# A change to a kernel

A Trainium2 kernel in raw Bass. Each change is traced through the code before it is run; then its result is given, and at the end why.

## The inputs

From the reference program:

~~~python
kernel_name = 'mk_adj_resnorm_d1_adj_r2_20b569'
_drawn_inputs = setup_inputs
def setup_inputs(seed: int=0):
    np.random.seed(seed)
    _w = jnp.asarray
    def _rec_inputs():
        import jax
        import jax.numpy as jnp
        _gk = jax.random.key(seed)
        x = 0.0002141 + 1 * jax.random.normal(jax.random.fold_in(_gk, 1), (8192, 128), jnp.float32)
        _a = jax.random.bernoulli(jax.random.fold_in(_gk, 2), 0.000976562, (8192, 8192))
        _a = jnp.logical_or(_a, jnp.swapaxes(_a, -1, -2))
        _a = jnp.logical_or(_a, jnp.eye(8192, dtype=bool))
        adj = _a.astype(jnp.int32)
        return (x, adj)
    x, adj = _rec_inputs()
    def _L0_gnn_setup():
        import jax, jax.numpy as jnp
        import numpy as np
        N, IN_DIM, OUT_DIM, K = (3072, 128, 32, 4)
        NEG_SLOPE = 0.2
        key = jax.random.key(seed)
        k1, k2, k3, k4 = jax.random.split(key, 4)
        h = jax.random.normal(k1, (N, IN_DIM), dtype=jnp.float32)
        adj = jax.random.randint(k2, (N, N), 0, 2, dtype=jnp.int32)
        W = jax.random.normal(k3, (OUT_DIM * K, IN_DIM), dtype=jnp.float32) * (1.414 / np.sqrt(IN_DIM))
        a = jax.random.normal(k4, (K, 2 * OUT_DIM), dtype=jnp.float32) * (1.414 / np.sqrt(OUT_DIM))
        return {'h': h, 'adj': adj, 'W': W, 'a': a}
    _L0_gnn_all = _L0_gnn_setup()
    _L0_gnn_in = {k: v for k, v in _L0_gnn_all.items() if k in ('W', 'a')}
    del _L0_gnn_all
    return {'x': x, 'adj': adj, 'L0_gnn_W': _L0_gnn_in['W'], 'L0_gnn_a': _L0_gnn_in['a']}
def setup_inputs(seed=0):
    import zlib
    import numpy as np
    out = dict(_drawn_inputs(seed))
    spreads = {}
    factors = {}
    for name, (base, spread) in spreads.items():
        noise = np.random.default_rng([zlib.crc32(name.encode()), seed]).standard_normal(out[name].shape)
        drawn = base * np.exp(spread * noise) if base else spread * noise
        out[name] = jnp.asarray(drawn.astype(out[name].dtype))
    for name, factor in factors.items():
        out[name] = (out[name] * factor).astype(out[name].dtype)
    return out
~~~

## The kernel

This version passes the check below.

~~~python
from contextlib import ExitStack
import concourse.bass as bass
from concourse import mybir
def gat_layernorm(nc, x, adj, W, a, out):
    fp32, bf16, fp16, i32 = mybir.dt.float32, mybir.dt.bfloat16, mybir.dt.float16, mybir.dt.int32
    ALU = mybir.AluOpType
    ACT = mybir.ActivationFunctionType
    AX = mybir.AxisListType
    P = 128
    N, D_IN = x.shape
    HEADS, D_OUT = a.shape[0], a.shape[1] // 2
    D_ALL = HEADS * D_OUT
    SLOPE, EPS = 0.2, 1e-5
    STEEP = 2.0 ** 40
    EXPONENT_BITS = 0x7F800000
    TINY = 1e-37
    IB = 4
    ROWS = IB * P
    GROUPS = N // ROWS
    JB = N // P
    TJ = 4
    TILES = JB // TJ
    OCT = 2 * TJ
    OCTS = JB // OCT
    XT = N // ROWS
    NM = 4
    HC = D_OUT + 1
    BP, FP = 3, 2
    BC, FC = BP * HC, FP * HC
    CH = BC + FC
    CHUNKS = IB * HEADS
    PER_BANK = 512 // CH
    BANKS = -(-CHUNKS // PER_BANK)
    USED = PER_BANK * CH
    ACT_HEADS = 3
    PC = D_ALL + 2 * HEADS
    ctx = ExitStack()
    with ctx:
        def sb(name, shape, dt):
            return ctx.enter_context(nc.sbuf_tensor(name, shape, dt))
        def sem(name):
            return ctx.enter_context(nc.semaphore(name))
        G_words = sb("G", [P, JB, HEADS * BC], bf16)
        G = G_words[:, :, :].rearrange("p j (h s c) -> p j h s c", h=HEADS, s=BP)
        F = sb("F", [P, JB, HEADS, FP, HC], fp16)
        M = sb("M", [P, JB, HEADS, FP, HC], fp16)
        s_all = sb("s_all", [P, 2, HEADS, ROWS], fp32)
        adj_t = sb("adj_t", [P, 2, IB, TJ * P], i32)
        conv = sb("conv", [P, 2, IB, TJ * P], bf16)
        mask = sb("mask", [P, NM, ROWS], bf16)
        step = sb("step", [P, 2, ACT_HEADS, ROWS], bf16)
        T = sb("T", [P, 2, HEADS, ROWS], bf16)
        xr = sb("xr", [P, 2, IB, D_IN], fp32)
        res, y = xr[:, 0], xr[:, 1]
        T_words = T[:, :, :, :].rearrange("p n h r -> p (n h r)").bitcast(fp32)
        w_sb, identf, proj = T_words[:, 0:D_IN], T_words[:, D_IN:D_IN + P], T_words[:, D_IN + P:D_IN + P + PC]
        a_blk = sb("a_blk", [P, 2 * HEADS], fp32)
        identb = sb("identb", [P, P], bf16)
        zeros = sb("zeros", [P, 2], bf16)
        d_act = sb("d_act", [P, OCT, ACT_HEADS], fp32)
        d_dve = sb("d_dve", [P, OCT, HEADS - ACT_HEADS], fp32)
        s_row = step[0:HEADS].rearrange("p n h r -> p (n h r)").bitcast(fp32)[:, 0:2 * ROWS].rearrange("p (n r) -> p n r", n=2)
        sd = sb("sd", [P, JB, 2 * HEADS], fp32)
        d_steep, d_neg = sd[:, :, 0:HEADS], sd[:, :, HEADS:2 * HEADS]
        Bv, Fv = (s_all[:, 1, h, 0:JB * HEADS].rearrange("p (j h) -> p j h", h=HEADS) for h in range(2))
        alpha = sb("alpha", [P, JB, HEADS], fp32)
        beta = sb("beta", [P, JB, HEADS], fp32)
        d_part = sb("d_part", [P, HEADS], fp32)
        d_max = sb("d_max", [P, HEADS], fp32)
        wh_part = sb("wh_part", [P, 2 * XT], fp32)
        wh_big = sb("wh_big", [P, 2], fp32)
        sigma = sb("sigma", [P, 2], fp32)
        late = sb("late", [P, CHUNKS * CH], fp32)
        wide = late[:, 0:2 * TJ * HEADS * 2 * HC].rearrange("p (n t h k c) -> p n t h k c", n=2, t=TJ, h=HEADS, k=2)
        xT = late[:, 0:2 * ROWS].rearrange("p (n r) -> p n r", n=2)
        acc_sb = late[:, :].rearrange("p (k c) -> p k c", c=CH)
        rden = sb("rden", [P, IB, HEADS], fp32)
        stats = sb("stats", [P, IB, 6], fp32)
        mv = sb("mv", [P, IB, 2], fp32)
        rstd = sb("rstd", [P, IB], fp32)
        eps_t = sb("eps_t", [P, 1], fp32)
        half_t = sb("half_t", [P, IB], fp32)
        Wh = G_words[:, :, :].bitcast(fp32)[:, :, 0:D_ALL]
        bank = [ctx.enter_context(nc.psum_tensor(f"bank{n}", [P, 512], fp32)) for n in range(8)]
        acc, tr, sp = bank[0:BANKS], bank[BANKS:8], bank[BANKS - 2:BANKS]
        trb = [t[:, :].bitcast(bf16) for t in tr]
        sT = nc.dram_tensor("sT_scratch", [HEADS, N], fp32, kind="Internal").ap()
        x_v = x.rearrange("(t b p) f -> t p b f", b=IB, p=P)
        o_v = out.rearrange("(t b p) f -> t p b f", b=IB, p=P)
        adj_v = adj.rearrange("(g b p) (c n) -> g c p b n", b=IB, p=P, n=TJ * P)
        sT_v = sT.rearrange("h (t n) -> t h n", n=ROWS)
        consts_set = sem("consts_set")
        w_loaded = sem("w_loaded")
        x_loaded = [sem(f"x_loaded{n}") for n in range(2)]
        xT_psum = sem("xT_psum")
        xT_copied = sem("xT_copied")
        wT_psum = sem("wT_psum")
        proj_set = sem("proj_set")
        wh_psum = sem("wh_psum")
        wh_copied = sem("wh_copied")
        s_copied = sem("s_copied")
        s_stored = sem("s_stored")
        s_loaded = [sem(f"s_loaded{n}") for n in range(2)]
        d_part_set = sem("d_part_set")
        d_max_set = sem("d_max_set")
        args_set = sem("args_set")
        exps_set = sem("exps_set")
        wide_set = sem("wide_set")
        part_set = sem("part_set")
        f_set = sem("f_set")
        m_set = sem("m_set")
        rest1_set = sem("rest1_set")
        rest2_set = sem("rest2_set")
        adj_loaded = [sem(f"adj_loaded{n}") for n in range(2)]
        converted = sem("converted")
        begun = sem("begun")
        transposed = sem("transposed")
        mask_set = sem("mask_set")
        step_set = sem("step_set")
        d_act_set = sem("d_act_set")
        d_dve_set = sem("d_dve_set")
        T_dve = sem("T_dve")
        T_act = sem("T_act")
        early_done = sem("early_done")
        block_done = sem("block_done")
        acc_done = sem("acc_done")
        acc_dve = sem("acc_dve")
        acc_act = sem("acc_act")
        res_loaded = sem("res_loaded")
        var_set = sem("var_set")
        rstd_set = sem("rstd_set")
        y_set = sem("y_set")
        stored = sem("stored")
        dve_chain = sem("dve_chain")
        def chunks_of(b):
            return min(PER_BANK, CHUNKS - b * PER_BANK)
        def counts(eng, q, n):
            return [q + k + 1 if isinstance(q, int) else eng.snap(q + k + 1) for k in range(n)]
        block = ctx.enter_context(nc.Block())
        LEAD = 2
        def done(n):
            return n + LEAD
        def freed(n):
            return done(n - 1)
        @block.sync
        def _(sync):
            sync.sem_inc(stored, 16 * LEAD)
            sync.sem_inc(s_stored, 16 * LEAD)
            sync.dma_start(w_sb, W[:, :]).then_inc(w_loaded, 16)
            sync.wait_ge(consts_set, 1)
            for h in range(HEADS):
                for side in range(2):
                    sync.dma_start(a_blk[h * D_OUT:(h + 1) * D_OUT, side * HEADS + h:side * HEADS + h + 1],
                                   a[h:h + 1, side * D_OUT:(side + 1) * D_OUT].rearrange("o n -> n o")
                                   ).then_inc(w_loaded, 16)
            def x_tile(t, n, waits):
                if waits:
                    sync.wait_ge(xT_psum, t - 1)
                sync.dma_start(xr[:, n], x_v[t]).then_inc(x_loaded[n], 16)
            def s_store(t, n):
                sync.wait_ge(s_copied, done(t + 1))
                sync.dma_start(sT_v[t], s_row[:, n]).then_inc(s_stored, 16)
            x_tile(0, 0, False)
            x_tile(1, 1, False)
            def adj_tile(g, c, t, n):
                sync.wait_ge(converted, freed(t))
                sync.dma_start(adj_t[:, n], adj_v[g, c]).then_inc(adj_loaded[n], 16)
            with sync.Fori(0, XT // 2 - 1) as u:
                t = 2 * u
                for n in range(2):
                    x_tile(t + n + 2, n, True)
                    s_store(t + n, n)
            for n in range(2):
                s_store(XT - 2 + n, n)
            sync.wait_ge(s_stored, 16 * done(XT))
            def load_s(g, n):
                src = sT_v[g].unsqueeze(0).to_broadcast([P, HEADS, ROWS])
                sync.dma_start(s_all[:, n], src).then_inc(s_loaded[n], 16)
            load_s(0, 0)
            def tiles(g, lo, hi):
                with sync.Fori(lo // 2, hi // 2) as u:
                    c = 2 * u
                    for n in range(2):
                        adj_tile(g, c + n, g * TILES + c + n, n)
            def group(g, n, first=False, last=False):
                tiles(g, 0, TILES // 2)
                if not first:
                    sync.wait_ge(y_set, done(g))
                    sync.dma_start(o_v[g - 1], y).then_inc(stored, 16)
                else:
                    sync.wait_ge(part_set, done(3 * (JB // TJ)))
                if not last:
                    load_s(g + 1, 1 - n)
                sync.dma_start(res, x_v[g]).then_inc(res_loaded, 16)
                tiles(g, TILES // 2, TILES)
            group(0, 0, first=True)
            with sync.Fori(0, GROUPS // 2 - 1) as u:
                g = 2 * u + 1
                group(g, 1)
                group(g + 1, 0)
            group(GROUPS - 1, 1, last=True)
            sync.wait_ge(y_set, done(GROUPS))
            sync.dma_start(o_v[GROUPS - 1], y).then_inc(stored, 16)
            sync.wait_ge(stored, 16 * done(GROUPS))
        @block.gpsimd
        def _(pool):
            pool.sem_inc(converted, LEAD)
            nc.gpsimd.memset(a_blk[:, :], 0.0)
            nc.gpsimd.memset(zeros[:, :], 0.0)
            nc.gpsimd.memset(eps_t[:, :], EPS)
            nc.gpsimd.memset(half_t[:, :], -0.5)
            nc.gpsimd.memset(identb[:, :], 0.0)
            nc.gpsimd.memset(identf, 0.0).then_inc(consts_set, 1)
            pool.wait_ge(consts_set, 1)
            nc.gpsimd.affine_select(out=identb[:, :], in_=identb[:, :], compare_op=ALU.not_equal, fill=1.0,
                                    base=0, pattern=[[-1, P]], channel_multiplier=1).then_inc(consts_set, 1)
            nc.gpsimd.affine_select(out=identf, in_=identf, compare_op=ALU.not_equal, fill=1.0,
                                    base=0, pattern=[[-1, P]], channel_multiplier=1).then_inc(consts_set, 1)
            pool.wait_ge(d_part_set, 1)
            nc.gpsimd.partition_all_reduce(d_max[:, :], d_part[:, :], P, bass.bass_isa.ReduceOp.max).then_inc(d_max_set, 1)
            pool.wait_ge(d_part_set, 2)
            nc.gpsimd.partition_all_reduce(wh_big[:, 1:2], wh_big[:, 0:1], P, bass.bass_isa.ReduceOp.max).then_inc(d_max_set, 1)
            with pool.Fori(0, JB // TJ // 2) as u:
                m = 2 * u
                for n in range(2):
                    pool.wait_ge(part_set, done(3 * m + n + 3))
                    nc.gpsimd.tensor_tensor(wide[:, n, :, :, 0], wide[:, n, :, :, 0], G[:, bass.ds((m + n) * TJ, TJ), :, 1, :],
                                            ALU.subtract).then_inc(rest2_set, 1)
            def convert(t, n, pair, first=False):
                pool.wait_ge(adj_loaded[n], 16 * pair + 16)
                if not first:
                    pool.wait_ge(transposed, (t - 1) * TJ)
                pool.sem_inc(begun, 1)
                nc.gpsimd.tensor_copy(conv[:, n], adj_t[:, n]).then_inc(converted, 1)
            def pairs(g, lo, hi):
                with pool.Fori(lo, hi) as c:
                    for n in range(2):
                        pair = g * (TILES // 2) + c
                        convert(2 * pair + n, n, pair)
            for n in range(2):
                convert(n, n, 0, first=True)
            def inverse_deviation(g):
                pool.wait_ge(var_set, g + 1)
                nc.gpsimd.tensor_tensor(rstd[:, :], mv[:, :, 1], half_t[:, :], ALU.pow).then_inc(rstd_set, 1)
            pairs(0, 1, TILES // 2)
            with pool.Fori(1, GROUPS) as g:
                pairs(g, 0, 2)
                inverse_deviation(g - 1)
                pairs(g, 2, TILES // 2)
            inverse_deviation(GROUPS - 1)
        @block.scalar
        def _(act):
            for ready in (step_set, part_set, xT_copied, s_copied, acc_act):
                act.sem_inc(ready, LEAD)
            act.wait_ge(wT_psum, 1)
            nc.scalar.copy(proj, sp[0][:, 0:PC]).then_inc(proj_set, 1)
            with act.Fori(0, XT // 2) as u:
                t = 2 * u
                for n in range(2):
                    act.wait_ge(xT_psum, t + n + 1)
                    if n == 0:
                        act.wait_ge(wh_psum, done(t))
                    nc.scalar.copy(xT[:, n], tr[n][:, :]).then_inc(xT_copied, 1)
                for n in range(2):
                    act.wait_ge(wh_psum, done(t + n + 1))
                    act.wait_ge(s_stored, 16 * done(t))
                    nc.scalar.copy(s_row[:, n], sp[n][0:HEADS, :]).then_inc(s_copied, 1)
            act.wait_ge(args_set, 1)
            nc.scalar.activation(Bv[:, :, :], Bv[:, :, :], ACT.Exp)
            nc.scalar.activation(Fv[:, :, :], Fv[:, :, :], ACT.Exp, scale=SLOPE)
            nc.scalar.activation(alpha[:, :, :], alpha[:, :, :], ACT.Exp)
            nc.scalar.activation(beta[:, :, :], beta[:, :, :], ACT.Exp).then_inc(exps_set, 1)
            with act.Fori(0, JB // TJ // 2) as u:
                m = 2 * u
                for part, ready in ((0, wide_set), (1, rest1_set), (2, rest2_set)):
                    for n in range(2):
                        act.wait_ge(ready, m + n + 1)
                        blk = bass.ds((m + n) * TJ, TJ)
                        last = nc.scalar.copy(G[:, blk, :, part, :], wide[:, n, :, :, 0])
                        if part == 0:
                            last = nc.scalar.activation(F[:, blk, :, 0, :], wide[:, n, :, :, 1], ACT.Copy,
                                                        scale=sigma[:, 0:1])
                        last.then_inc(part_set, 1)
            def octet(g, o, n, after_first=None):
                nth = counts(act, g * JB + o * OCT, OCT)
                act.wait_ge(step_set, nth[0] + (LEAD - 1))
                nc.scalar.copy(d_act[:, :, :], d_steep[:, bass.ds(o * OCT, OCT), 0:ACT_HEADS]).then_inc(d_act_set, 1)
                act.wait_ge(d_act_set, g * OCTS + o + 1)
                for k in range(OCT):
                    act.wait_ge(T_act, nth[k])
                    for h in range(ACT_HEADS):
                        last = nc.scalar.activation(step[:, k % 2, h], s_all[:, n, h], ACT.Sigmoid, scale=STEEP,
                                                    bias=d_act[:, k, h:h + 1])
                    last.then_inc(step_set, 1)
                    if k == 0 and after_first is not None:
                        take_sums(after_first)
            def take_sums(g):
                act.wait_ge(acc_done, g + 1)
                act.wait_ge(y_set, done(g))
                for b in range(BANKS // 2, BANKS):
                    n_ch = chunks_of(b)
                    nc.scalar.copy(late[:, b * USED:b * USED + n_ch * CH], acc[b][:, 0:n_ch * CH]).then_inc(acc_act, 1)
            def group(g, n, first=False):
                act.wait_ge(s_loaded[n], 8 * (g + 2 - n))
                octet(g, 0, n, None if first else g - 1)
                with act.Fori(1, OCTS) as o:
                    octet(g, o, n)
            group(0, 0, first=True)
            with act.Fori(0, GROUPS // 2 - 1) as u:
                g = 2 * u + 1
                group(g, 1)
                group(g + 1, 0)
            group(GROUPS - 1, 1)
            take_sums(GROUPS - 1)
        @block.vector
        def _(dve):
            links = [0]
            def link(ins):
                links[0] += 1
                ins.then_inc(dve_chain, 1)
                return links[0]
            for ready in (T_act, T_dve, wh_copied, acc_dve, y_set):
                dve.sem_inc(ready, LEAD)
            with dve.Fori(0, XT // 2) as u:
                t = 2 * u
                for n in range(2):
                    dve.wait_ge(wh_psum, done(t + n + 1))
                    for half in range(2):
                        src = acc[2 * n + half][:, 0:2 * PC].rearrange("p (b c) -> p b c", b=2)
                        blk = bass.ds((t + n) * IB + 2 * half, 2)
                        nc.vector.tensor_copy(Wh[:, blk, :], src[:, :, 0:D_ALL])
                        nc.vector.tensor_reduce(wh_part[:, bass.ds(2 * (t + n) + half, 1)], src[:, :, 0:D_ALL], AX.XY,
                                                ALU.max, apply_absolute_value=True)
                        nc.vector.tensor_copy(sd[:, blk, :], src[:, :, D_ALL:PC]).then_inc(wh_copied, 1)
            dve.wait_ge(wh_copied, done(2 * XT))
            s_c, d_c = sd[:, :, 0:HEADS], sd[:, :, HEADS:2 * HEADS]
            nc.vector.tensor_reduce(d_part[:, :], d_c.rearrange("p j h -> p h j"), AX.X, ALU.max).then_inc(d_part_set, 1)
            dve.wait_ge(dve_chain, link(nc.vector.tensor_reduce(wh_big[:, 0:1], wh_part[:, :], AX.X, ALU.max)))
            nc.vector.tensor_scalar(wh_big[:, 0:1], wh_big[:, 0:1], 1.0, None, ALU.max).then_inc(d_part_set, 1)
            dve.wait_ge(d_max_set, 1)
            D_b = d_max[:, :].unsqueeze(1).to_broadcast([P, JB, HEADS])
            nc.vector.tensor_tensor(Bv[:, :, :], d_c, D_b, ALU.subtract)
            nc.vector.tensor_tensor(Fv[:, :, :], d_c, D_b, ALU.subtract)
            dve.wait_ge(dve_chain, link(nc.vector.tensor_tensor(alpha[:, :, :], s_c, D_b, ALU.add)))
            dve.wait_ge(dve_chain, link(nc.vector.scalar_tensor_tensor(
                beta[:, :, :], alpha[:, :, :], SLOPE, alpha[:, :, :], ALU.mult, ALU.max)))
            zs = late[:, 0:JB * HEADS].rearrange("p (j h) -> p j h", h=HEADS)
            dve.wait_ge(dve_chain, link(nc.vector.tensor_tensor(zs, alpha[:, :, :], beta[:, :, :], ALU.subtract)))
            dve.wait_ge(dve_chain, link(nc.vector.scalar_tensor_tensor(
                beta[:, :, :], alpha[:, :, :], SLOPE, beta[:, :, :], ALU.mult, ALU.subtract)))
            dve.wait_ge(dve_chain, link(nc.vector.tensor_scalar(d_steep, d_neg, STEEP, None, ALU.mult)))
            nc.vector.tensor_scalar(d_neg, d_neg, -1.0, None, ALU.mult)
            nc.vector.tensor_copy(alpha[:, :, :], zs).then_inc(args_set, 1)
            dve.wait_ge(d_max_set, 2)
            dve.wait_ge(dve_chain, link(nc.vector.tensor_scalar(
                sigma[:, 0:1].bitcast(i32), wh_big[:, 1:2].bitcast(i32), EXPONENT_BITS, None, ALU.bitwise_and)))
            dve.wait_ge(dve_chain, link(nc.vector.tensor_scalar(sigma[:, 1:2], sigma[:, 0:1], 2.0 ** -14, None, ALU.mult)))
            dve.wait_ge(dve_chain, link(nc.vector.reciprocal(sigma[:, 0:1], sigma[:, 1:2])))
            dve.wait_ge(exps_set, 1)
            nc.vector.tensor_scalar(beta[:, :, :], beta[:, :, :], sigma[:, 1:2], -1.0, ALU.mult, ALU.mult)
            def weigh(m, n):
                blk = bass.ds((m + n) * TJ, TJ)
                wh = Wh[:, blk, :].rearrange("p j (h c) -> p j h c", h=HEADS)
                for k, v in enumerate((Bv, Fv)):
                    vb = v[:, blk, :]
                    nc.vector.tensor_copy(wide[:, n, :, :, k, D_OUT], vb)
                    last = nc.vector.tensor_tensor(wide[:, n, :, :, k, 0:D_OUT], wh,
                                                   vb.unsqueeze(3).to_broadcast([P, TJ, HEADS, D_OUT]), ALU.mult)
                last.then_inc(wide_set, 1)
            dve.wait_ge(args_set, 1)
            with dve.Fori(0, JB // TJ // 2) as u:
                m = 2 * u
                dve.wait_ge(part_set, done(3 * m))
                for n in range(2):
                    weigh(m, n)
                for n in range(2):
                    dve.wait_ge(part_set, done(3 * m + n + 1))
                    blk = bass.ds((m + n) * TJ, TJ)
                    for t in range(TJ):
                        last = nc.vector.scalar_tensor_tensor(
                            F[:, (m + n) * TJ + t, :, 1, :], wide[:, n, t, :, 1], sigma[:, 0:1],
                            F[:, (m + n) * TJ + t, :, 0, :], ALU.mult, ALU.subtract)
                    last.then_inc(f_set, 1)
                    nc.vector.tensor_tensor(wide[:, n, :, :, 0], wide[:, n, :, :, 0], G[:, blk, :, 0, :],
                                            ALU.subtract).then_inc(rest1_set, 1)
            dve.wait_ge(f_set, JB // TJ)
            nc.vector.tensor_scalar(M[:, :, :, :, :], F[:, :, :, :, :], -1.0, None, ALU.mult).then_inc(m_set, 1)
            def take_mask(k, nth):
                dve.wait_ge(transposed, nth)
                nc.vector.tensor_scalar(mask[:, k % NM], trb[k % 2][:, 0:ROWS], 0.0, None,
                                        ALU.not_equal).then_inc(mask_set, 1)
            def octet(g, o, n, ahead=True):
                nth = counts(dve, g * JB + o * OCT, OCT + 1)
                dve.wait_ge(T_dve, nth[0] + (LEAD - 1))
                nc.vector.tensor_copy(d_dve[:, :, :], d_neg[:, bass.ds(o * OCT, OCT), ACT_HEADS:HEADS]).then_inc(d_dve_set, 1)
                dve.wait_ge(d_dve_set, g * OCTS + o + 1)
                for k in range(OCT):
                    b = k % 2
                    dve.wait_ge(mask_set, nth[k])
                    dve.wait_ge(early_done, nth[k])
                    for h in range(ACT_HEADS, HEADS):
                        last = nc.vector.scalar_tensor_tensor(
                            T[:, b, h], s_all[:, n, h], d_dve[:, k, h - ACT_HEADS:h - ACT_HEADS + 1],
                            mask[:, k % NM], ALU.is_ge, ALU.mult)
                    last.then_inc(T_dve, 1)
                    if k + 1 < OCT or ahead:
                        take_mask(k + 1, nth[k + 1])
                    dve.wait_ge(block_done, nth[k])
                    dve.wait_ge(step_set, nth[k] + LEAD)
                    nc.vector.tensor_tensor(T[:, b, 0:ACT_HEADS], step[:, b],
                                            mask[:, k % NM].unsqueeze(1).to_broadcast([P, ACT_HEADS, ROWS]),
                                            ALU.mult).then_inc(T_act, 1)
                    yield
            def finish(g):
                got = [0]
                def wait_last(ins):
                    got[0] += 1
                    ins.then_inc(dve_chain, 1)
                    dve.wait_ge(dve_chain, CHAIN0 + g * CHAIN_STEP + got[0])
                rows = bass.ds(g * IB, IB)
                def per_row(v, width):
                    return v.rearrange("p b h -> p (b h)").unsqueeze(2).to_broadcast([P, CHUNKS, width])
                top, low = acc_sb[:, :, 0:HC], acc_sb[:, :, BC:BC + HC]
                dve.wait_ge(acc_act, done((g + 1) * (BANKS - BANKS // 2)))
                dve.wait_ge(acc_dve, done((g + 1) * (BANKS // 2)))
                nc.vector.tensor_tensor(low, low, acc_sb[:, :, BC + HC:CH], ALU.add)
                wait_last(nc.vector.tensor_tensor(top, top, acc_sb[:, :, HC:2 * HC], ALU.add))
                yield
                wait_last(nc.vector.tensor_tensor(top, top, acc_sb[:, :, 2 * HC:BC], ALU.add))
                yield
                nc.vector.tensor_tensor(low, low, per_row(beta[:, rows, :], HC), ALU.mult)
                wait_last(nc.vector.tensor_tensor(top, top, per_row(alpha[:, rows, :], HC), ALU.mult))
                yield
                wait_last(nc.vector.tensor_tensor(top, top, low, ALU.add))
                yield
                wait_last(nc.vector.tensor_scalar(rden[:, :, :], top[:, :, D_OUT].rearrange("p (b h) -> p b h", h=HEADS),
                                                  TINY, None, ALU.max))
                wait_last(nc.vector.reciprocal(rden[:, :, :], rden[:, :, :]))
                dve.wait_ge(stored, 16 * done(g))
                wait_last(nc.vector.tensor_tensor(y.rearrange("p b (h c) -> p (b h) c", h=HEADS), top[:, :, 0:D_OUT],
                                                  per_row(rden[:, :, :], D_OUT), ALU.mult))
                yield
                dve.wait_ge(res_loaded, 16 * g + 16)
                wait_last(nc.vector.tensor_tensor(y, y, res, ALU.add))
                yield
                for b in range(IB):
                    last = nc.vector.bn_stats(stats[:, b], y[:, b])
                wait_last(last)
                yield
                for b in range(IB):
                    last = nc.vector.bn_aggr(mv[:, b], stats[:, b])
                wait_last(last)
                nc.vector.tensor_scalar(mv[:, :, 1], mv[:, :, 1], EPS, None, ALU.add).then_inc(var_set, 1)
                yield
                yield
                dve.wait_ge(rstd_set, g + 1)
                for b in range(IB):
                    last = nc.vector.tensor_scalar(y[:, b], y[:, b], mv[:, b, 0:1], rstd[:, b:b + 1],
                                                   ALU.subtract, ALU.mult)
                last.then_inc(y_set, 1)
            CHAIN0, CHAIN_STEP = links[0], 10
            def take_sums(g):
                dve.wait_ge(acc_done, g + 1)
                for b in range(BANKS // 2):
                    nc.vector.tensor_copy(late[:, b * USED:(b + 1) * USED], acc[b][:, 0:USED]).then_inc(acc_dve, 1)
            def group(g, n, first=False, last=False):
                dve.wait_ge(s_loaded[n], 8 * (g + 2 - n))
                steps = octet(g, 0, n)
                next(steps)
                if first:
                    for _ in steps:
                        pass
                else:
                    take_sums(g - 1)
                    closing = finish(g - 1)
                    for steps in (steps, octet(g, 1, n)):
                        for _ in steps:
                            next(closing, None)
                    for _ in closing:
                        pass
                with dve.Fori(1 if first else 2, OCTS - last) as o:
                    for _ in octet(g, o, n):
                        pass
                if last:
                    for _ in octet(g, OCTS - 1, n, ahead=False):
                        pass
            take_mask(0, 1)
            group(0, 0, first=True)
            with dve.Fori(0, GROUPS // 2 - 1) as u:
                g = 2 * u + 1
                group(g, 1)
                group(g + 1, 0)
            group(GROUPS - 1, 1, last=True)
            take_sums(GROUPS - 1)
            for _ in finish(GROUPS - 1):
                pass
        @block.tensor
        def _(pe):
            for ready in (early_done, block_done, wh_psum):
                pe.sem_inc(ready, LEAD)
            pe.wait_ge(consts_set, 3)
            pe.wait_ge(w_loaded, 16 * (1 + 2 * HEADS))
            nc.tensor.transpose(sp[0][:, 0:P], w_sb, identf)
            nc.tensor.matmul(sp[0][:, P:PC], w_sb, a_blk[:, :], start=True, stop=True).then_inc(wT_psum, 1)
            pe.wait_ge(proj_set, 1)
            with pe.Fori(0, XT // 2) as u:
                t = 2 * u
                for n in range(2):
                    pe.wait_ge(x_loaded[n], 8 * t + 16)
                    pe.wait_ge(xT_copied, done(t))
                    for b in range(IB):
                        last = nc.tensor.transpose(tr[n][:, b * P:(b + 1) * P], xr[:, n, b], identf)
                    last.then_inc(xT_psum, 1)
                for n in range(2):
                    pe.wait_ge(xT_copied, done(t + n + 1))
                    if n == 0:
                        pe.wait_ge(wh_copied, done(2 * t))
                        pe.wait_ge(s_copied, done(t))
                    for b in range(IB):
                        nc.tensor.matmul(acc[2 * n + b // 2][:, (b % 2) * PC:(b % 2 + 1) * PC],
                                         xT[:, n, b * P:(b + 1) * P], proj, start=True, stop=True)
                    nc.tensor.matmul(sp[n][0:HEADS, :], proj[:, D_ALL:D_ALL + HEADS], xT[:, n],
                                     start=True, stop=True).then_inc(wh_psum, 1)
            def transpose_block(tile, k, nth=None):
                b = k % 2
                if k % TJ == 0:
                    pe.wait_ge(converted, done(tile + k // TJ + 1))
                if nth is not None:
                    pe.wait_ge(mask_set, nth[k - 2])
                for r in range(IB):
                    last = nc.tensor.transpose(trb[b][:, r * P:(r + 1) * P],
                                               conv[:, (k // TJ) % 2, r, (k % TJ) * P:(k % TJ + 1) * P], identb[:, :])
                last.then_inc(transposed, 1)
            G_flat = G_words[:, :, :].rearrange("p j c -> p (j c)")
            F_flat = F[:, :, :, :, :].rearrange("p j h s c -> p (j h s c)")
            M_flat = M[:, :, :, :, :].rearrange("p j h s c -> p (j h s c)")
            def chunk(r, h):
                n = r * HEADS + h
                return acc[n // PER_BANK], n % PER_BANK * CH
            def add_block(g_at, f_at, k, nth):
                b = k % 2
                def add(lhsT, flat, start, width, dst):
                    return nc.tensor.matmul(dst, lhsT, flat[:, bass.ds(start, width)], start=False, stop=False,
                                            skip_group_check=True)
                pe.wait_ge(mask_set, nth[k])
                for r in range(IB):
                    h = 0
                    while h < HEADS:
                        bank_h, col = chunk(r, h)
                        n = min(HEADS - h, PER_BANK - col // CH)
                        dst = bank_h[:, col:col + n * CH].rearrange("p (n c) -> p n c", c=CH)[:, :, BC:CH]
                        add(mask[:, k % NM, r * P:(r + 1) * P], M_flat, f_at + (k * HEADS + h) * FC, n * FC, dst)
                        h += n
                for heads, ready, free in ((range(ACT_HEADS, HEADS), T_dve, early_done),
                                           (range(ACT_HEADS), T_act, block_done)):
                    pe.wait_ge(ready, nth[k] + LEAD)
                    for h in heads:
                        for flat, at, width, first in ((G_flat, g_at, BC, 0), (F_flat, f_at, FC, BC)):
                            for r in range(IB):
                                bank_h, col = chunk(r, h)
                                last = add(T[:, b, h, r * P:(r + 1) * P], flat, at + (k * HEADS + h) * width, width,
                                           bank_h[:, col + first:col + first + width])
                    last.then_inc(free, 1)
            def octet(g, o, ahead):
                nth = counts(pe, g * JB + o * OCT, OCT)
                tile = g * TILES + o * (OCT // TJ)
                g_at, f_at = o * (OCT * HEADS * BC), o * (OCT * HEADS * FC)
                if not isinstance(o, int):
                    g_at, f_at = pe.snap(g_at), pe.snap(f_at)
                for k in range(OCT):
                    if k + 2 < OCT or ahead:
                        transpose_block(tile, k + 2, nth)
                    add_block(g_at, f_at, k, nth)
            def open_sums(g):
                pe.wait_ge(acc_dve, done(g * (BANKS // 2)))
                pe.wait_ge(acc_act, done(g * (BANKS - BANKS // 2)))
                for b in range(BANKS):
                    nc.tensor.matmul(acc[b][:, USED:USED + 2], identb[:, :], zeros[:, :], start=True, stop=False,
                                     skip_group_check=True)
            def close_sums():
                for b in range(BANKS):
                    last = nc.tensor.matmul(acc[b][:, USED:USED + 2], identb[:, :], zeros[:, :], start=False, stop=True,
                                            skip_group_check=True)
                last.then_inc(acc_done, 1)
            pe.wait_ge(m_set, 1)
            pe.wait_ge(part_set, done(3 * (JB // TJ)))
            pe.wait_ge(s_copied, done(XT))
            for k in range(2):
                transpose_block(0, k)
            with pe.Fori(0, GROUPS - 1) as g:
                open_sums(g)
                with pe.Fori(0, OCTS) as o:
                    octet(g, o, True)
                close_sums()
            open_sums(GROUPS - 1)
            with pe.Fori(0, OCTS - 1) as o:
                octet(GROUPS - 1, o, True)
            octet(GROUPS - 1, OCTS - 1, False)
            close_sums()
_INS = ["x", "adj", "L0_gnn_W", "L0_gnn_a"]
def kernel(**inputs):
    import numpy as np
    import concourse.bacc as bacc
    from concourse.bass_utils import run_bass_kernel_spmd
    nc = bacc.Bacc("TRN2", target_bir_lowering=False, num_devices=1)
    arrays, args = {}, []
    for name in _INS:
        v = np.ascontiguousarray(inputs[name])
        arrays[f"in_{name}"] = v
        args.append(nc.dram_tensor(f"in_{name}", v.shape, mybir.dt.from_np(v.dtype), kind="ExternalInput").ap())
    shape = inputs["x"].shape
    args.append(nc.dram_tensor("out", shape, mybir.dt.float32, kind="ExternalOutput").ap())
    gat_layernorm(nc, *args)
    r = run_bass_kernel_spmd(nc, [arrays], core_ids=[0])
    return r.results[0]["out"]
~~~

## The check

Each version is built for the chip and then run in the instruction-level simulator with its race detector on. The run must end, and the outputs must be finite and agree with the reference within bounds. A version can fail by a data race, a semaphore race, a deadlock, NaN or inf, wrong values, a read of memory that it has not written, or a refusal by the build. The simulator fills memory that was never written with NaN and refuses most reads of bytes that still belong to an earlier tile.

## Change 1, to the kernel above

~~~diff
--- before.py
+++ after.py
@@ -19,8 +19,7 @@
     GROUPS = N // ROWS
     JB = N // P
     TJ = 4
-    TILES = JB // TJ
-    OCT = 2 * TJ
+    OCT = 8
     OCTS = JB // OCT
     XT = N // ROWS
     NM = 4
@@ -32,7 +31,8 @@
     PER_BANK = 512 // CH
     BANKS = -(-CHUNKS // PER_BANK)
     USED = PER_BANK * CH
-    ACT_HEADS = 3
+    ACT_HEADS = 2
+    DVE_HEAD, POOL_HEAD = 2, 3
     PC = D_ALL + 2 * HEADS
     ctx = ExitStack()
     with ctx:
@@ -45,10 +45,10 @@
         F = sb("F", [P, JB, HEADS, FP, HC], fp16)
         M = sb("M", [P, JB, HEADS, FP, HC], fp16)
         s_all = sb("s_all", [P, 2, HEADS, ROWS], fp32)
-        adj_t = sb("adj_t", [P, 2, IB, TJ * P], i32)
-        conv = sb("conv", [P, 2, IB, TJ * P], bf16)
+        adj_t = sb("adj_t", [P, 2, IB, OCT * P], bf16)
         mask = sb("mask", [P, NM, ROWS], bf16)
         step = sb("step", [P, 2, ACT_HEADS, ROWS], bf16)
+        step_pool = sb("step_pool", [P, 2, ROWS], bf16)
         T = sb("T", [P, 2, HEADS, ROWS], bf16)
         xr = sb("xr", [P, 2, IB, D_IN], fp32)
         res, y = xr[:, 0], xr[:, 1]
@@ -58,8 +58,9 @@
         identb = sb("identb", [P, P], bf16)
         zeros = sb("zeros", [P, 2], bf16)
         d_act = sb("d_act", [P, OCT, ACT_HEADS], fp32)
-        d_dve = sb("d_dve", [P, OCT, HEADS - ACT_HEADS], fp32)
-        s_row = step[0:HEADS].rearrange("p n h r -> p (n h r)").bitcast(fp32)[:, 0:2 * ROWS].rearrange("p (n r) -> p n r", n=2)
+        d_dve = sb("d_dve", [P, OCT], fp32)
+        d_pool = sb("d_pool", [P, OCT], fp32)
+        s_row = T_words[0:HEADS, 512:512 + 2 * ROWS].rearrange("p (n r) -> p n r", n=2)
         sd = sb("sd", [P, JB, 2 * HEADS], fp32)
         d_steep, d_neg = sd[:, :, 0:HEADS], sd[:, :, HEADS:2 * HEADS]
         Bv, Fv = (s_all[:, 1, h, 0:JB * HEADS].rearrange("p (j h) -> p j h", h=HEADS) for h in range(2))
@@ -87,7 +88,7 @@
         sT = nc.dram_tensor("sT_scratch", [HEADS, N], fp32, kind="Internal").ap()
         x_v = x.rearrange("(t b p) f -> t p b f", b=IB, p=P)
         o_v = out.rearrange("(t b p) f -> t p b f", b=IB, p=P)
-        adj_v = adj.rearrange("(g b p) (c n) -> g c p b n", b=IB, p=P, n=TJ * P)
+        adj_v = adj.rearrange("(g b p) (c n) -> g c p b n", b=IB, p=P, n=OCT * P)
         sT_v = sT.rearrange("h (t n) -> t h n", n=ROWS)
         consts_set = sem("consts_set")
         w_loaded = sem("w_loaded")
@@ -112,15 +113,17 @@
         rest1_set = sem("rest1_set")
         rest2_set = sem("rest2_set")
         adj_loaded = [sem(f"adj_loaded{n}") for n in range(2)]
-        converted = sem("converted")
         begun = sem("begun")
         transposed = sem("transposed")
         mask_set = sem("mask_set")
         step_set = sem("step_set")
         d_act_set = sem("d_act_set")
         d_dve_set = sem("d_dve_set")
+        d_pool_set = sem("d_pool_set")
         T_dve = sem("T_dve")
         T_act = sem("T_act")
+        T_pool = sem("T_pool")
+        step_pool_set = sem("step_pool_set")
         early_done = sem("early_done")
         block_done = sem("block_done")
         acc_done = sem("acc_done")
@@ -162,9 +165,6 @@
                 sync.dma_start(sT_v[t], s_row[:, n]).then_inc(s_stored, 16)
             x_tile(0, 0, False)
             x_tile(1, 1, False)
-            def adj_tile(g, c, t, n):
-                sync.wait_ge(converted, freed(t))
-                sync.dma_start(adj_t[:, n], adj_v[g, c]).then_inc(adj_loaded[n], 16)
             with sync.Fori(0, XT // 2 - 1) as u:
                 t = 2 * u
                 for n in range(2):
@@ -177,13 +177,7 @@
                 src = sT_v[g].unsqueeze(0).to_broadcast([P, HEADS, ROWS])
                 sync.dma_start(s_all[:, n], src).then_inc(s_loaded[n], 16)
             load_s(0, 0)
-            def tiles(g, lo, hi):
-                with sync.Fori(lo // 2, hi // 2) as u:
-                    c = 2 * u
-                    for n in range(2):
-                        adj_tile(g, c + n, g * TILES + c + n, n)
             def group(g, n, first=False, last=False):
-                tiles(g, 0, TILES // 2)
                 if not first:
                     sync.wait_ge(y_set, done(g))
                     sync.dma_start(o_v[g - 1], y).then_inc(stored, 16)
@@ -192,7 +186,6 @@
                 if not last:
                     load_s(g + 1, 1 - n)
                 sync.dma_start(res, x_v[g]).then_inc(res_loaded, 16)
-                tiles(g, TILES // 2, TILES)
             group(0, 0, first=True)
             with sync.Fori(0, GROUPS // 2 - 1) as u:
                 g = 2 * u + 1
@@ -204,7 +197,9 @@
             sync.wait_ge(stored, 16 * done(GROUPS))
         @block.gpsimd
         def _(pool):
-            pool.sem_inc(converted, LEAD)
+            pool.sem_inc(T_pool, LEAD)
+            for n in range(2):
+                nc.gpsimd.dma_start(adj_t[:, n], adj_v[0, n]).then_inc(adj_loaded[n], 16)
             nc.gpsimd.memset(a_blk[:, :], 0.0)
             nc.gpsimd.memset(zeros[:, :], 0.0)
             nc.gpsimd.memset(eps_t[:, :], EPS)
@@ -226,27 +221,48 @@
                     pool.wait_ge(part_set, done(3 * m + n + 3))
                     nc.gpsimd.tensor_tensor(wide[:, n, :, :, 0], wide[:, n, :, :, 0], G[:, bass.ds((m + n) * TJ, TJ), :, 1, :],
                                             ALU.subtract).then_inc(rest2_set, 1)
-            def convert(t, n, pair, first=False):
-                pool.wait_ge(adj_loaded[n], 16 * pair + 16)
-                if not first:
-                    pool.wait_ge(transposed, (t - 1) * TJ)
-                pool.sem_inc(begun, 1)
-                nc.gpsimd.tensor_copy(conv[:, n], adj_t[:, n]).then_inc(converted, 1)
-            def pairs(g, lo, hi):
-                with pool.Fori(lo, hi) as c:
-                    for n in range(2):
-                        pair = g * (TILES // 2) + c
-                        convert(2 * pair + n, n, pair)
-            for n in range(2):
-                convert(n, n, 0, first=True)
+            def load_tile(g, c, t, n):
+                pool.wait_ge(transposed, (t - 1) * OCT)
+                nc.gpsimd.dma_start(adj_t[:, n], adj_v[g, c]).then_inc(adj_loaded[n], 16)
             def inverse_deviation(g):
                 pool.wait_ge(var_set, g + 1)
                 nc.gpsimd.tensor_tensor(rstd[:, :], mv[:, :, 1], half_t[:, :], ALU.pow).then_inc(rstd_set, 1)
-            pairs(0, 1, TILES // 2)
-            with pool.Fori(1, GROUPS) as g:
-                pairs(g, 0, 2)
-                inverse_deviation(g - 1)
-                pairs(g, 2, TILES // 2)
+            def octet(g, o, n, half, load=True, next_group=False, rstd_of=None):
+                if load:
+                    g_next, o_next = (g + 1, 0) if next_group else (g, o + 1)
+                    load_tile(g_next, o_next, g * OCTS + o + 1, 1 - half)
+                nth = counts(pool, g * JB + o * OCT, OCT)
+                pool.wait_ge(T_pool, nth[0] + (LEAD - 1))
+                pool.sem_inc(begun, 1)
+                nc.gpsimd.tensor_copy(d_pool[:, :], d_neg[:, bass.ds(o * OCT, OCT), POOL_HEAD]).then_inc(d_pool_set, 1)
+                pool.wait_ge(d_pool_set, g * OCTS + o + 1)
+                for k in range(OCT):
+                    pool.wait_ge(T_pool, nth[k] + (LEAD - 2))
+                    pool.sem_inc(begun, 1)
+                    nc.gpsimd.tensor_scalar(step_pool[:, k % 2], s_all[:, n, POOL_HEAD], d_pool[:, k:k + 1], None,
+                                            ALU.is_ge).then_inc(step_pool_set, 1)
+                    pool.wait_ge(step_pool_set, nth[k])
+                    pool.wait_ge(mask_set, nth[k])
+                    pool.wait_ge(early_done, nth[k])
+                    nc.gpsimd.tensor_tensor(T[:, k % 2, POOL_HEAD], step_pool[:, k % 2], mask[:, k % NM],
+                                            ALU.mult).then_inc(T_pool, 1)
+                    if k == 1 and rstd_of is not None:
+                        inverse_deviation(rstd_of)
+            def group(g, n, first=False, last=False):
+                pool.wait_ge(s_loaded[n], 8 * (g + 2 - n))
+                octet(g, 0, n, 0, load=not first)
+                octet(g, 1, n, 1, rstd_of=None if first else g - 1)
+                with pool.Fori(1, OCTS // 2 - 1) as u:
+                    for half in range(2):
+                        octet(g, 2 * u + half, n, half)
+                octet(g, OCTS - 2, n, 0)
+                octet(g, OCTS - 1, n, 1, load=not last, next_group=True)
+            group(0, 0, first=True)
+            with pool.Fori(0, GROUPS // 2 - 1) as u:
+                g = 2 * u + 1
+                group(g, 1)
+                group(g + 1, 0)
+            group(GROUPS - 1, 1, last=True)
             inverse_deviation(GROUPS - 1)
         @block.scalar
         def _(act):
@@ -392,17 +408,14 @@
             def octet(g, o, n, ahead=True):
                 nth = counts(dve, g * JB + o * OCT, OCT + 1)
                 dve.wait_ge(T_dve, nth[0] + (LEAD - 1))
-                nc.vector.tensor_copy(d_dve[:, :, :], d_neg[:, bass.ds(o * OCT, OCT), ACT_HEADS:HEADS]).then_inc(d_dve_set, 1)
+                nc.vector.tensor_copy(d_dve[:, :], d_neg[:, bass.ds(o * OCT, OCT), DVE_HEAD]).then_inc(d_dve_set, 1)
                 dve.wait_ge(d_dve_set, g * OCTS + o + 1)
                 for k in range(OCT):
                     b = k % 2
                     dve.wait_ge(mask_set, nth[k])
                     dve.wait_ge(early_done, nth[k])
-                    for h in range(ACT_HEADS, HEADS):
-                        last = nc.vector.scalar_tensor_tensor(
-                            T[:, b, h], s_all[:, n, h], d_dve[:, k, h - ACT_HEADS:h - ACT_HEADS + 1],
-                            mask[:, k % NM], ALU.is_ge, ALU.mult)
-                    last.then_inc(T_dve, 1)
+                    nc.vector.scalar_tensor_tensor(T[:, b, DVE_HEAD], s_all[:, n, DVE_HEAD], d_dve[:, k:k + 1],
+                                                   mask[:, k % NM], ALU.is_ge, ALU.mult).then_inc(T_dve, 1)
                     if k + 1 < OCT or ahead:
                         take_mask(k + 1, nth[k + 1])
                     dve.wait_ge(block_done, nth[k])
@@ -521,15 +534,16 @@
                                          xT[:, n, b * P:(b + 1) * P], proj, start=True, stop=True)
                     nc.tensor.matmul(sp[n][0:HEADS, :], proj[:, D_ALL:D_ALL + HEADS], xT[:, n],
                                      start=True, stop=True).then_inc(wh_psum, 1)
-            def transpose_block(tile, k, nth=None):
+            def transpose_block(pair, half, k, nth=None):
                 b = k % 2
-                if k % TJ == 0:
-                    pe.wait_ge(converted, done(tile + k // TJ + 1))
+                pair, half = (pair + 1, 0) if half and k >= OCT else (pair, half + k // OCT)
+                if k % OCT == 0:
+                    pe.wait_ge(adj_loaded[half], 16 * pair + 16)
                 if nth is not None:
                     pe.wait_ge(mask_set, nth[k - 2])
                 for r in range(IB):
                     last = nc.tensor.transpose(trb[b][:, r * P:(r + 1) * P],
-                                               conv[:, (k // TJ) % 2, r, (k % TJ) * P:(k % TJ + 1) * P], identb[:, :])
+                                               adj_t[:, half, r, k % OCT * P:(k % OCT + 1) * P], identb[:, :])
                 last.then_inc(transposed, 1)
             G_flat = G_words[:, :, :].rearrange("p j c -> p (j c)")
             F_flat = F[:, :, :, :, :].rearrange("p j h s c -> p (j h s c)")
@@ -551,7 +565,7 @@
                         dst = bank_h[:, col:col + n * CH].rearrange("p (n c) -> p n c", c=CH)[:, :, BC:CH]
                         add(mask[:, k % NM, r * P:(r + 1) * P], M_flat, f_at + (k * HEADS + h) * FC, n * FC, dst)
                         h += n
-                for heads, ready, free in ((range(ACT_HEADS, HEADS), T_dve, early_done),
+                for heads, ready, free in (([DVE_HEAD], T_dve, None), ([POOL_HEAD], T_pool, early_done),
                                            (range(ACT_HEADS), T_act, block_done)):
                     pe.wait_ge(ready, nth[k] + LEAD)
                     for h in heads:
@@ -560,16 +574,17 @@
                                 bank_h, col = chunk(r, h)
                                 last = add(T[:, b, h, r * P:(r + 1) * P], flat, at + (k * HEADS + h) * width, width,
                                            bank_h[:, col + first:col + first + width])
-                    last.then_inc(free, 1)
-            def octet(g, o, ahead):
+                    if free is not None:
+                        last.then_inc(free, 1)
+            def octet(g, u, half, ahead=True):
+                o, pair = 2 * u + half, g * (OCTS // 2) + u
                 nth = counts(pe, g * JB + o * OCT, OCT)
-                tile = g * TILES + o * (OCT // TJ)
                 g_at, f_at = o * (OCT * HEADS * BC), o * (OCT * HEADS * FC)
                 if not isinstance(o, int):
                     g_at, f_at = pe.snap(g_at), pe.snap(f_at)
                 for k in range(OCT):
                     if k + 2 < OCT or ahead:
-                        transpose_block(tile, k + 2, nth)
+                        transpose_block(pair, half, k + 2, nth)
                     add_block(g_at, f_at, k, nth)
             def open_sums(g):
                 pe.wait_ge(acc_dve, done(g * (BANKS // 2)))
@@ -586,16 +601,19 @@
             pe.wait_ge(part_set, done(3 * (JB // TJ)))
             pe.wait_ge(s_copied, done(XT))
             for k in range(2):
-                transpose_block(0, k)
+                transpose_block(0, 0, k)
             with pe.Fori(0, GROUPS - 1) as g:
                 open_sums(g)
-                with pe.Fori(0, OCTS) as o:
-                    octet(g, o, True)
+                with pe.Fori(0, OCTS // 2) as u:
+                    for half in range(2):
+                        octet(g, u, half)
                 close_sums()
             open_sums(GROUPS - 1)
-            with pe.Fori(0, OCTS - 1) as o:
-                octet(GROUPS - 1, o, True)
-            octet(GROUPS - 1, OCTS - 1, False)
+            with pe.Fori(0, OCTS // 2 - 1) as u:
+                for half in range(2):
+                    octet(GROUPS - 1, u, half)
+            for half in range(2):
+                octet(GROUPS - 1, OCTS // 2 - 1, half, ahead=half == 0)
             close_sums()
 _INS = ["x", "adj", "L0_gnn_W", "L0_gnn_a"]
 def kernel(**inputs):
~~~

### Trace

1. Inventory of the diff.
 - Constants: `OCT = 8`, `TILES` gone, `ACT_HEADS = 2`, `DVE_HEAD, POOL_HEAD = 2, 3`.
 - `adj_t` becomes bf16 `[P, 2, IB, 1024]`; `conv` goes; `step` shrinks; `step_pool` and `d_pool` are added; `d_dve` is `[P, OCT]`; `s_row` moves from `step` into `T_words[0:4, 512:1536]`; `adj_v` is cut into 1024 columns.
 - Semaphores: `converted` out; `d_pool_set`, `T_pool`, `step_pool_set` in.
 - Sync: adjacency loads removed.
 - Pool: casting DMAs into `adj_t`, conversion removed, head 3 computed into `T`.
 - DVE: only head 2 directly.
 - PE: transposes read `adj_t`; it waits for `T_dve`, then `T_pool`, and `early_done` follows head 3.

2. Sizes. N=8192, JB=64, OCTS=8, GROUPS=16. `adj_t` is 2·4·1024·2 = 16384 B, as large as the int32 version, and `conv` returns 8192 B. `step` plus `step_pool` is 4096+2048 = 6144 B, the old `step`. Space drops.

3. Is a casting DMA legal where it is issued? `nc.gpsimd.dma_start(adj_t[:, n], adj_v[0, n])` goes int32 to bf16. The Trainium skill's DMA page ties casts to the GpSimd software path, and that is the issuer. Each transfer has 128·4 = 512 source runs of 4 KiB with a contiguous last dimension; both sides are `[128, 4, 1024]`. Values 0 and 1 are exact in bf16.

4. Tile numbering. Pool octet (g,o) loads tile `g*8+o+1` into slot `1-half`. Tiles 0 and 1 are preloaded; octet (0,0) has `load=not first` = False; octet (0,1) loads tile 2 into slot 0. Octets 2 to 5 come from `pool.Fori(1, 3)`, then 6 and 7. Octet (0,7) takes `next_group`: `adj_v[1, 0]`, tile 8, slot 0. Octet (1,0) loads tile 9 into slot 1. Octet (15,6) loads tile 127, and (15,7) loads nothing. Every tile is loaded once.

5. Can a load overwrite a slot still being transposed? Tile t replaces t-2 and waits for `transposed >= (t-1)*8`, which means tiles 0 to t-2 are entirely transposed. For t=2 the value is 8, exactly tile 0's blocks. That wait also covers the previous transfer on the same `adj_loaded[n]`, since those transposes waited for it. So no two transfers on one semaphore are in flight together.

6. PE side of the loads. `transpose_block(pair, half, k)` with half=0, k=8 gives (pair,1), waiting for 16·pair+16 on slot 1. With half=1, k=8 it gives (pair+1,0). At group 0, u=3, half=1 the wait is 16·4+16 = 80 on slot 0: tiles 0, 2, 4, 6, 8 make five transfers, 80. Last: pair 63, slot 1 wants 1024, which is 64 odd tiles. The final octet has `ahead=False` and stops at its own k=7. The counts match.

7. Could Pool and PE wait on each other for a tile? PE first needs tile o+1 at k=6 of octet o. Pool issues it at the start of octet o, needing transposes only up to octet o-1's last block. Pool's own product for that block already required its mask, hence its transpose. No cycle.

8. `s_row` in `T`. `T` has 2·4·512·2 = 8192 B, 2048 fp32 words; `w_sb`, `identf`, `proj` end at word 392, so words 512 to 1535 are clear of them. Can the main loop overwrite `s_row` before its stores finish? Pool and DVE both begin a group with `wait_ge(s_loaded[n], 8 * (g + 2 - n))`, 16 at g=0, and `load_s(0, 0)` is issued after `sync.wait_ge(s_stored, 16 * done(XT))`. For `identf` and `proj`, `mask_set` follows a transpose behind the projections on PE, whose matmuls complete in program order. Ordered.

9. Pool's first trips. `T_pool` starts at 2. Octet 0 waits `nth[0]+1` = 2, copies `d_pool`, waits `d_pool_set >= 1`. Block 0: `T_pool >= 1`, `tensor_scalar` into `step_pool[:,0]`, `step_pool_set >= 1`, `mask_set >= 1`, `early_done >= 1` (LEAD 2 satisfies), product, `T_pool` = 3. Block 2 waits `T_pool >= 3`, so block 0's product has read slot 0 before it is rewritten. At octet 1 the wait is 10 = 2+8, all eight products, so `d_pool` is free. The explicit `step_pool_set` wait orders Pool's write and read.

10. Head 3 in `T`. PE waits `T_pool >= B+1+2`, meaning block B's product. Pool's rewrite for B waits `early_done >= B+1`, i.e. blocks through B-2 done after the head 3 matmuls. Head 2's matmuls precede those on PE, so the single increment serves `T[:, b, DVE_HEAD]` as well.

11. Mask reuse with a new reader. `take_mask(k+1)` at block B overwrites block B-3's slot after `early_done >= B+1`, proving block B-2 consumed Pool's `T`, hence Pool read mask B-3. Closed.

12. Is `d_neg` ready for Pool? DVE writes it before the `alpha` copy that raises `args_set`; DVE is strict FIFO; `wide_set`, `part_set` and Pool's `wait_ge(part_set, …)` follow. Operands are SBUF only: fp32 input, fp32 `[P, 1]` scalar, bf16 output. `s >= -d` is the comparison DVE made before.

13. `s_all` overwrite. `load_s(g+1, 1-n)` waits `y_set >= done(g)`, i.e. `finish(g-1)`, which waited for `acc_done` after all PE reads of `T_pool` results of g-1. Pool's reads of that slot are past. For g=0, `part_set` protects Bv and Fv. Removing the sync tile loops therefore loses no needed pacing; `res` and `y` remain tied to `y_set`, `stored` and `res_loaded`.

14. Does `inverse_deviation` now close a cycle? It runs on Pool after block 1 of octet 1. DVE's `finish` yields nine times: seven resumptions in octet 0 (blocks 1 to 7) reach `bn_stats`, the eighth, after octet 1's block 0, raises `var_set`. DVE gets there needing Pool only for earlier blocks. It waits `rstd_set` after block 2, and that block needs `early_done` only through block 0, plus ACT and its mask. Pool needs only `var_set`. No cycle. The last group calls it separately after the loops, so 16 in all.

15. Group boundary: PE stops in `open_sums(g)` until the sums are taken; DVE first does block 0, whose take-ahead mask of block 1 was transposed at k=7 of the previous octet from a tile Pool loaded in octet (g-1,7). Pool can do blocks 0 and 1 ahead, then stops on `mask_set`. Progress holds.

16. Weighing. No fault followed through. The riskiest new access is the casting DMA into `adj_t` over a tile PE may be transposing, closed by `pool.wait_ge(transposed, (t - 1) * OCT)`; next is `s_row` inside `T`, closed by the `s_loaded` waits. Residual doubt lies with builder limits on dynamic casting DMAs. The version is expected to pass.

Verdict before the run: it passes the check (chance of passing: 84 in 100).

### Result

The version passed the check.

## Why change 1 passed

A near version was refused by the build:

~~~text
ValueError: I-238: Engine Pool is invalid for TensorScalarPtr instruction. Must be DVE. A scalar_tensor_tensor runs only on the Vector engine (DVE), and the compiler refuses the program. Use nc.vector.scalar_tensor_tensor
  line 196, in gat_layernorm: @block.gpsimd
  line 254, in _: group(0, 0, first=True)
  line 247, in group: octet(g, 0, n, 0, load=not first)
  line 241, in octet: nc.gpsimd.scalar_tensor_tensor(T[:, k % 2, POOL_HEAD], s_all[:, n, POOL_HEAD], d_pool[:, k:k + 1],
~~~

From that version to this one:

~~~diff
--- before.py
+++ after.py
@@ -49,4 +49,5 @@
         mask = sb("mask", [P, NM, ROWS], bf16)
         step = sb("step", [P, 2, ACT_HEADS, ROWS], bf16)
+        step_pool = sb("step_pool", [P, 2, ROWS], bf16)
         T = sb("T", [P, 2, HEADS, ROWS], bf16)
         xr = sb("xr", [P, 2, IB, D_IN], fp32)
@@ -60,5 +61,5 @@
         d_dve = sb("d_dve", [P, OCT], fp32)
         d_pool = sb("d_pool", [P, OCT], fp32)
-        s_row = mask[0:HEADS].rearrange("p n r -> p (n r)").bitcast(fp32)[:, 0:2 * ROWS].rearrange("p (n r) -> p n r", n=2)
+        s_row = T_words[0:HEADS, 512:512 + 2 * ROWS].rearrange("p (n r) -> p n r", n=2)
         sd = sb("sd", [P, JB, 2 * HEADS], fp32)
         d_steep, d_neg = sd[:, :, 0:HEADS], sd[:, :, HEADS:2 * HEADS]
@@ -123,4 +124,5 @@
         T_act = sem("T_act")
         T_pool = sem("T_pool")
+        step_pool_set = sem("step_pool_set")
         early_done = sem("early_done")
         block_done = sem("block_done")
@@ -236,9 +238,13 @@
                 pool.wait_ge(d_pool_set, g * OCTS + o + 1)
                 for k in range(OCT):
+                    pool.wait_ge(T_pool, nth[k] + (LEAD - 2))
+                    pool.sem_inc(begun, 1)
+                    nc.gpsimd.tensor_scalar(step_pool[:, k % 2], s_all[:, n, POOL_HEAD], d_pool[:, k:k + 1], None,
+                                            ALU.is_ge).then_inc(step_pool_set, 1)
+                    pool.wait_ge(step_pool_set, nth[k])
                     pool.wait_ge(mask_set, nth[k])
                     pool.wait_ge(early_done, nth[k])
-                    pool.sem_inc(begun, 1)
-                    nc.gpsimd.scalar_tensor_tensor(T[:, k % 2, POOL_HEAD], s_all[:, n, POOL_HEAD], d_pool[:, k:k + 1],
-                                                   mask[:, k % NM], ALU.is_ge, ALU.mult).then_inc(T_pool, 1)
+                    nc.gpsimd.tensor_tensor(T[:, k % 2, POOL_HEAD], step_pool[:, k % 2], mask[:, k % NM],
+                                            ALU.mult).then_inc(T_pool, 1)
                     if k == 1 and rstd_of is not None:
                         inverse_deviation(rstd_of)
~~~

The riskiest place is the new Pool work for head 3: the instruction must be one that Pool accepts, and the split then needs its own ordering.

The near version fused compare and mask in one `nc.gpsimd.scalar_tensor_tensor(T[:, k % 2, POOL_HEAD], ...)`. The build stopped there: "Engine Pool is invalid for TensorScalarPtr instruction. Must be DVE". That rule comes from the message. DVE's use of the same operation for `DVE_HEAD` is legal.

This version does the work with `nc.gpsimd.tensor_scalar(step_pool[:, k % 2], ..., ALU.is_ge)` followed by `nc.gpsimd.tensor_tensor(..., ALU.mult)`, and the build accepted both.

The split adds a buffer that one instruction writes and the next reads. `pool.wait_ge(step_pool_set, nth[k])` orders the read after the write. `pool.wait_ge(T_pool, nth[k] + (LEAD - 2))` orders reuse: block 2 waits for 3, and `T_pool` starts at 2, so block 0's product has finished with slot 0. A version without either wait was not run. The mask is guarded by `mask_set`, and `T` by `early_done`, raised after the head 3 matmuls.

On a chip. No chip run of this version is shown, and a pass in the simulator leaves that open.

The trace in hindsight. The forecast was right. Steps 9 to 11 decided the ordering: the recount gives block 2 waiting for 3, octet 1 waiting for 10, and block B waiting for blocks through B-2. The nine yields of step 14 and the 80 and 1024 of step 6 also hold.

There is one gap. Step 12 closes the new Pool instructions with "Operands are SBUF only", which covers memory and dtype but not whether Pool accepts the operation. That is exactly where the near version failed, so legality there rested on a guess. The pass settles it for the build, and settles step 16's doubt about "builder limits on dynamic casting DMAs".

To carry over. When elementwise work moves from the Vector engine to Pool, check that each operation itself is accepted on Pool, not only its operands; a fused `scalar_tensor_tensor` is not. If it is split in two, check the wait between write and read of the new buffer and the wait before its slot is reused.
